# A change to a kernel

A Trainium2 kernel in raw Bass for eight cores. Each change is traced through the code before it is run; then its result is given, and at the end why.

## The inputs

The reference program's inputs, by name, type and shape, before any split over the cores:

~~~text
x: float32 [8, 64, 256, 4]
x_txt: int32 [8, 77]
L0_tok_Wq_w: float32 [64, 64]
L0_tok_Wq_b: float32 [64]
L0_tok_Wk_w: float32 [64, 64]
L0_tok_Wk_b: float32 [64]
L0_tok_Wv_w: float32 [64, 64]
L0_tok_Wv_b: float32 [64]
L0_tok_w_bias: float32 [256, 256]
L0_tok_out_w: float32 [256, 256]
L0_tok_out_b: float32 [256]
L0_tok_ln_g: float32 [256]
L0_tok_ln_b: float32 [256]
L0_tok_local_mask: bool [256, 256]
L0_txt_emb_table: float32 [50257, 64]
L0_txt_conv_w: float32 [3, 64, 64]
L0_txt_conv_b: float32 [64]
L0_txt_spos0: float32 [64, 64]
L0_txt_spos1: float32 [64, 64]
L0_attn_q_proj_weight: float32 [256, 256]
L0_attn_k_proj_weight: float32 [256, 256]
L0_attn_v_proj_weight: float32 [256, 256]
L0_attn_o_proj_weight: float32 [256, 256]
L0_ffn_w_gate: int32 [768, 256]
L0_ffn_w_up: int32 [768, 256]
L0_ffn_w_down: int32 [256, 768]
~~~

## The kernel

This version passes the check below. Parts that the changes do not touch are left out, as marked.

~~~python
from contextlib import ExitStack
import numpy as np
import concourse.bass as bass
from concourse import mybir
CORES = 8
F, L, H4 = 64, 256, 4
MODEL = H4 * F
T = 77
S = L + T
HEADS, HD = 16, 16
HIDDEN = 768
P = 128
CH = MODEL // P
HC = HIDDEN // P
TILES = [(0, P), (P, P), (2 * P, T)]
QT = S // 3
# ... lines 17 to 20 left out
SB = -(-S // 32)
EPS = 1e-5
MASKED = -1e30
# ... lines 24 to 26 left out
STK = 64
GROUPS = HEADS // 4
# ... lines 29 to 49 left out
def place(unit):
    kind, pr, f = unit
    if kind == "P":
        return (0, 3)[pr]
    if kind == "M":
        return 1 if f else (0, 2)[pr % 2]
    return (2, 0)[(pr + f + (pr == HPAIRS - 1)) % 2]
def read_out(unit):
    kind, pr, f = unit
    return {"P": ("low_ready", 2 * pr + 2), "M": ("row_max", 2 * pr + f + 1),
            "T": ("exp_done", 3 * pr + 2 * f + 1)}[kind]
FFN_ORDER = (2, 0, 1)
def build(nc, x_mix, x_flat, tokens, pos, wkvq, wbt, maskt, outw, rows3,
          emb, convw, spos, wqkv_t, wo_t, select, shift_rows, wgu, wd, out):
    f32, bf16, f16 = mybir.dt.float32, mybir.dt.bfloat16, mybir.dt.float16
    i32, u8 = mybir.dt.int32, mybir.dt.uint8
    ALU, ACT, AX = mybir.AluOpType, mybir.ActivationFunctionType, mybir.AxisListType
    ctx = ExitStack()
    with ctx:
# ... lines 69 to 76 stand in the diff
        half = sb("half", [P, 1])
        resid = sb("resid", [P, 3, MODEL])
        tok_sb = sb("tok_sb", [T, 1], i32)
        pos_sb = sb("pos_sb", [T, F])
        emb_sb = sb("emb_sb", [T, F])
        conv_sb = sb("conv_sb", [F + 1, 3, F])
        spos_sb = sb("spos_sb", [P, F])
        xcT = sb("xcT", [F + 1, T + 2])
        selx = sb("selx", [T, 2, F])
        smx = sb("smx", [T, 2])
        ssum = sb("ssum", [T, 2])
        srec = sb("srec", [T, 2])
        selT = sb("selT", [P, T])
        xs = sb("xs", [P, 2, 2, P])
        xf = sb("xf", [P, 2, MODEL])
        xfb = sb("xfb", [P, 2, MODEL])
        wkvq_sb = sb("wkvq_sb", [P, 5 * F + 1])
        pick = sb("pick", [P, P], bf16)
        bias_parts = sb("bias_parts", [P, 2 * F], bf16)
        bias_rest = sb("bias_rest", [P, 2 * F])
# ... lines 97 to 101 left out
        outw_sb = sb("outw_sb", [P, CH, MODEL])
        rows_sb = sb("rows_sb", [P, 3, MODEL])
        ekv = sb("ekv", [P, 2, 2, MODEL])
        tq = sb("tq", [P, CH, L])
        sg = sb("sg", [P, CH, L])
        rden = sb("rden", [P, CH, L])
# ... lines 108 to 115 stand in the diff
        sel_sb = sb("sel_sb", [P, 4, 4, P], f16)
        shift_sb = sb("shift_sb", [P, 1])
        xln = sb("xln", [P, 3, MODEL])
# ... lines 119 to 121 left out
        KS = sb("KS", [P, HPAIRS, S + S % 2], f16)
        V = sb("V", [P, 3, HEADS, 2 * HD])
        mx = sb("mx", [P, HPAIRS, 3, 2])
# ... lines 125 to 134 stand in the diff
        tg = sb("tg", [P, 2, S])
        ag = sb("ag", [P, 2, S])
        hh = sb("hh", [P, 2, S])
        hTh = sb("hTh", [P, HC, S], f16)
        hTl = sb("hTl", [P, HC, S], f16)
        ost = sb("ost", [P, 3, MODEL])
        wgu_sb = sb("wgu_sb", [P, 2, CH, HIDDEN], f16)
        wd_sb = sb("wd_sb", [P, HC, MODEL], f16)
        ones = nc.const_aps.tensor(1.0, [P, 512], bf16)
        PAIRS = [ctx.enter_context(nc.psum_tensor(f"banks{i}", [P, 1024], f32)) for i in range(4)]
        bank = [PAIRS[i // 2][:, 512 * (i % 2):512 * (i % 2) + 512] for i in range(8)]
        VALUES = (bank[0][:, 0:MODEL], bank[1][:, 0:MODEL], bank[7][:, 0:MODEL])
        RES = (bank[2][:, 0:MODEL], bank[5][:, 0:MODEL], bank[6][:, 0:MODEL])
        def stack_bank(u):
            return {0: bank[2:4], 1: bank[4:6]}.get(u[1], (bank[7], bank[7]))["QK".index(u[0])]
        WV = (bank[7], bank[7], bank[3], bank[4])
        MAXIMA = bank[6][:, 0:3 * QTE // 2].bitcast(f16)
        XFT = (bank[7], bank[4], bank[3])
        DEN = ((bank[5], bank[6]), (bank[0], bank[1]))
        NUM = (bank[7], bank[2])
        ROWS = (slice(0, F), slice(F, P))
        def by_head(a):
            return a.rearrange("p (q r d) -> p r q d", q=2, r=2)
# ... lines 158 to 176 stand in the diff
        names += [f"stacks_{pr}" for pr in range(HPAIRS) if pr not in BY_TENSOR]
        s = {n: ctx.enter_context(nc.semaphore(n)) for n in names}
        block = ctx.enter_context(nc.Block())
        @block.sync
        def _(sp):
            def load(dst, src, name):
                sp.dma_start(dst, src).then_inc(s[name], 16)
# ... lines 184 to 186 left out
            load(pos_sb[:, :], pos, "loaded_text")
            load(conv_sb[:, :, :], convw, "loaded_text")
            load(rows_sb[:, :, :], rows3, "loaded_rows")
            load(xf[:, :, :], x_flat, "loaded_xf")
            load(outw_sb[:, :, :], outw, "loaded_outw")
            load(spos_sb[:, :], spos, "loaded_text")
            load(shift_sb[:, :], shift_rows, "loaded_shift")
            sp.wait_ge(s["gathered"], 16)
# ... lines 195 to 198 left out
            for pr in range(HPAIRS):
                if pr in BY_TENSOR:
                    continue
                c, row = pr // 4, 2 * HD * (pr % 4)
                for halved, parts in (("high_ready", ((QS, q_hi, (0, 1)), (KS, k_hi, (0, 2)))),
                                      ("low_ready", ((QS, q_lo, (2,)), (KS, k_lo, (1,))))):
                    for qk, (stack, src, slots) in enumerate(parts):
                        sp.wait_ge(s[halved], 2 * c + qk + 1)
                        for slot in slots:
                            sp.dma_start(stack[slot:P:4, pr, 0:S], src[row:row + 2 * HD, c, :]) \
# ... lines 209 to 213 left out
            sp.dma_start(out[2 * P:S, :], ost[0:T, 2, :]).then_inc(s["out_stored"], 16)
            sp.wait_ge(s["out_stored"], 32)
        @block.gpsimd
# ... lines 217 to 236 stand in the diff
                g.tensor_tensor(xfb[:, t, :], xf[:, t, :], rows_sb[:, 0, :], ALU.add).then_inc(s["xfb_ready"], 1)
            def gate(t, c):
# ... lines 239 to 270 stand in the diff
                    pool.wait_ge(s["mt_tr"], pr - 1)
                m = mx[0:QT, pr, :, :]
                hi, lo = (mhl[0:QT, pr % 2, :, :].rearrange("p t (e w) -> p t e w", e=2)[:, :, :, 3 + 4 * n]
                          for n in range(2))
                g.tensor_scalar(hi, m, -1.0 / BIG, None, ALU.mult).then_inc(s["maxima_ready"], 1)
                pool.wait_ge(s["maxima_ready"], 3 * pr + 1)
                g.tensor_scalar(mbig[0:QT, :, :], hi, BIG, None, ALU.mult).then_inc(s["maxima_ready"], 1)
                pool.wait_ge(s["maxima_ready"], 3 * pr + 2)
                g.tensor_tensor(lo, m, mbig[0:QT, :, :], ALU.add).then_inc(s["maxima_ready"], 1)
            for u in UNITS:
                kind, pr, f = u
                if kind == "M" and f == 1:
                    split_max(pr)
                if kind != "T":
                    continue
                for kt in ((0,), (1, 2))[f]:
                    rows = TILES[kt][1]
                    pool.wait_ge(s["exp_done"], 3 * pr + kt + 1)
                    blk = probs[0:rows, pr, :, QOFF[kt]:QOFF[kt] + rows]
# ... lines 290 to 296 stand in the diff
        @block.scalar
        def _(act):
            a = nc.scalar
# ... lines 300 to 304 left out
            a.copy(bias_parts[:, :], wkvq_sb[:, 3 * F:5 * F]).then_inc(s["bias_split"], 1)
            a.activation(half_bq[:, :], wkvq_sb[:, 5 * F:5 * F + 1], ACT.Copy, scale=0.5).then_inc(s["half_bias"], 1)
# ... lines 307 to 311 left out
            a.activation(ew[:, :, :], wbm[:, :, :], ACT.Exp).then_inc(s["ew_ready"], 1)
            act.wait_ge(s["q_mm"], 1)
            act.wait_ge(s["half_bias"], 1)
# ... lines 315 to 321 stand in the diff
            act.wait_ge(s["loaded_shift"], 16)
            act.wait_ge(s["stack_zeros"], 1)
            a.activation(KS[:, 1:HPAIRS, :], QS[:, 1:HPAIRS, :], ACT.Identity, bias=shift_sb[:, 0:1]) \
                .then_inc(s["stack_consts"], 1)
            act.wait_ge(s["text_tr"], 1)
            act.wait_ge(s["dve_consts"], 2)
            a.copy(xcT[0:F, 2:T + 2], bank[5][0:F, 0:T]).then_inc(s["text_act"], 1)
            text = resid[0:T, 2, :].rearrange("p (k w f) -> p k w f", k=2, w=2)
            act.wait_ge(s["text_mm"], 1)
            a.copy(text[:, 1, 0, :], bank[6][0:T, 0:F]).then_inc(s["text_act"], 1)
            act.wait_ge(s["text_shifted"], 1)
            a.activation(selx[:, :, :], selx[:, :, :], ACT.Exp).then_inc(s["text_act"], 1)
            act.wait_ge(s["text_tr"], 2)
            a.copy(selT[:, :], bank[5][:, P:P + T]).then_inc(s["text_act"], 1)
            act.wait_ge(s["text_step"], 4)
            act.wait_ge(s["text_mm"], 2)
            for k, src in enumerate((bank[6][0:T, F:2 * F], bank[5][0:T, L:L + F])):
                a.activation(text[:, k, 1, :], src, ACT.Copy, scale=srec[:, k:k + 1]).then_inc(s["text_act"], 1)
            for n in range(2):
                t0, rows = TILES[n]
# ... lines 342 to 344 left out
            def high_halves(pr):
                for qk, dst in enumerate((q_hi, k_hi)):
                    act.wait_ge(s["qk_mm"], 2 * pr + qk + 1)
                    a.copy(dst[:, pr, :], PAIRS[(0, 3)[pr]][:, 512 * qk:512 * qk + S]).then_inc(s["high_ready"], 1)
# ... lines 349 to 363 left out
            act.wait_ge(s["zeros_ready"], 3)
            for u in UNITS:
# ... lines 366 to 374 left out
                elif kind == "T":
                    pair = PAIRS[place(u)]
                    act.wait_ge(s["st_mm"], 2 * pr + f + 1)
                    for kt in ((0,), (1, 2))[f]:
                        rows, off = TILES[kt][1], (0, 0, QW[1])[kt]
                        a.activation(probs[0:rows, pr, :, QOFF[kt]:QOFF[kt] + QW[kt]],
                                     pair[0:rows, :].rearrange("p (e w) -> p e w", e=2)[:, :, off:off + QW[kt]],
                                     ACT.Exp, scale=HD ** -0.5).then_inc(s["exp_done"], 1)
            for n, t in enumerate(FFN_ORDER):
                t0, rows = TILES[t]
# ... lines 385 to 387 left out
            act.wait_ge(s["ffn_applied"], len(TILES))
            for t, (_, rows) in enumerate(TILES):
                a.copy(resid[0:rows, t, :], RES[t][0:rows, :]).then_inc(s["resid_kept"], 1)
            for c in range(HC + 1):
                if c < HC:
# ... lines 393 to 395 left out
                    a.activation(tg[:, c % 2, :], GATE_UP[c % 2][0][:, 0:S], ACT.Tanh, scale=0.5 / 127.0) \
# ... lines 397 to 400 left out
            for n, r in enumerate(LAST):
# ... lines 402 to 404 left out
        def _(dve):
            v = nc.vector
            v.memset(pick[:, :], 0.0).then_inc(s["dve_consts"], 1)
            dve.wait_ge(s["dve_consts"], 1)
            for row in (0, F, F + 32):
# ... lines 410 to 415 stand in the diff
            dve.wait_ge(s["loaded_wkvq"], 16)
            dve.wait_ge(s["bias_split"], 1)
            v.tensor_tensor(bias_rest[F:P, :], bias[F:P, :], bias_parts[F:P, :], ALU.subtract) \
                .then_inc(s["bias_split"], 1)
            dve.wait_ge(s["bias_split"], 2)
            v.tensor_tensor(bias_parts[F:P, :], bias[F:P, :], bias_parts[F:P, :], ALU.subtract) \
                .then_inc(s["bias_split"], 1)
# ... lines 423 to 429 stand in the diff
            for t in range(2):
                dve.wait_ge(s["ek_ready"], t + 1)
                v.tensor_tensor(by_head(ekv[:, t, 0, :]), by_head(ekv[:, t, 1, :]), keys_values(t, 1), ALU.mult).then_inc(s["ekv_ready"], 1)
            xe_x1 = resid[0:T, 2, :].rearrange("p (k w f) -> p k w f", k=2, w=2)
            def average(t, c):
                r = slice(P * t, P * t + P)
                dve.wait_ge(s["num_mm"], t + 1)
                dve.wait_ge(s["gate_by_den"], CH * t + c + 1)
                v.tensor_tensor(yT[:, c, r], gd[:, c, r], NUM[t][:, P * c:P * c + P], ALU.mult).then_inc(s["y_ready"], 1)
            def invert(t, c):
# ... lines 440 to 455 stand in the diff
                def sums(self, t, src):
                    rows = TILES[t][1]
                    v.bn_stats(self.st[0:rows, t, :], src).then_inc(s[self.name + "_bn"], 1)
                def moments(self, t, count):
                    rows = TILES[t][1]
                    dve.wait_ge(s[self.name + "_bn"], count)
                    v.bn_aggr(self.mv[0:rows, t, :], self.st[0:rows, t, :]).then_inc(s[self.name + "_aggr"], 1)
                def add_eps(self, t, tiles):
                    rows = TILES[t][1]
                    dve.wait_ge(s[self.name + "_aggr"], tiles)
                    v.tensor_scalar(self.ve[0:rows, t:t + 1], self.mv[0:rows, t, 1:2], EPS, None, ALU.add) \
                        .then_inc(s[self.name + "_eps"], 1)
                def apply(self, t, count, src, dst):
                    rows = TILES[t][1]
# ... lines 470 to 524 stand in the diff
                          XT[2][:, 0:CH * P].rearrange("p (c w) -> p c w", c=CH)[:, :, 0:rows]) \
                .then_inc(s["xt_copied_last"], 1)
            def low_halves(c):
                pair = PAIRS[(0, 3)[c]]
                for qk, (hi, lo) in enumerate(((q_hi, q_lo), (k_hi, k_lo))):
                    dve.wait_ge(s["high_ready"], 2 * c + qk + 1)
                    v.tensor_tensor(lo[:, c, :], pair[:, 512 * qk:512 * qk + S], hi[:, c, :], ALU.subtract) \
                        .then_inc(s["low_ready"], 1)
            def row_max(u, pair):
                _, pr, f = u
                dve.wait_ge(s["row_max_mm"], 2 * pr + f + 1)
                both = pair[0:QT, :].rearrange("p (e w) -> p e w", e=2)
                for t, off in (((0, 0), (1, QT)), ((2, 0),))[f]:
                    last = v.tensor_reduce(mx[0:QT, pr, t, :], both[:, :, off:off + QT * (t + 1)], axis=AX.X,
                                           op=ALU.max)
                last.then_inc(s["row_max"], 1)
            def shift_queries(pr):
                dve.wait_ge(s["mt_tr"], pr + 1)
# ... lines 543 to 567 stand in the diff
            for u in UNITS:
                kind, pr, f = u
                if kind == "M":
                    row_max(u, PAIRS[place(u)])
                    if u == ("M", 1, 1):
# ... lines 573 to 601 stand in the diff
                dve.wait_ge(s["oproj_mm"], parts)
                ffn.sums(t, attended(t))
            def low_half(n):
                t0, rows = TILES[FFN_ORDER[n]]
                dve.wait_ge(s["fx_hi"], n + 1)
                v.tensor_tensor(xfl[:, :, t0:t0 + rows],
                                XFT[n][:, 0:CH * P].rearrange("p (c w) -> p c w", c=CH)[:, :, 0:rows],
                                xfh[:, :, t0:t0 + rows], ALU.subtract).then_inc(s["fx_lo"], 1)
            ffn_sums(2, 1)
            ffn.moments(2, 1)
            ffn_sums(0, 2)
            ffn.add_eps(2, 1)
            ffn.moments(0, 2)
            ffn_sums(1, 3)
            ffn.add_eps(0, 2)
# ... lines 617 to 624 left out
            for c in range(HC):
                gate, up = GATE_UP[c % 2]
                dve.wait_ge(s["tanh_done"], c + 1)
                v.scalar_tensor_tensor(out=ag[:, c % 2, :], in0=tg[:, c % 2, :], scalar=1.0, in1=gate[:, 0:S],
                                       op0=ALU.add, op1=ALU.mult).then_inc(s["a_ready"], 1)
# ... lines 630 to 641 left out
            for t, (_, rows) in enumerate(TILES):
                dve.wait_ge(s["down_mm"], t + 1)
                v.scalar_tensor_tensor(out=ost[0:rows, t, :], in0=DOWN[t][0:rows, 0:MODEL],
                                       scalar=1.0 / (127.0 * HSCALE), in1=resid[0:rows, t, :],
                                       op0=ALU.mult, op1=ALU.add).then_inc(s["final_ready"], 1)
        @block.tensor
        def _(pe):
            mm, tr = nc.tensor.matmul, nc.tensor.transpose
# ... lines 650 to 674 left out
            def average(dst, nd, t, c):
                for kt in range(2):
                    last = mm(dst, ekv[:, kt, nd, P * c:P * c + P], ew[:, kt, P * t:P * t + P],
                              start=(kt == 0), stop=(kt == 1))
                return last
            def denominators(t):
                for c in range(CH):
                    average(DEN[t][c][:, 0:P], 1, t, c).then_inc(s["den_mm"], 1)
            def numerators(t):
                for c in range(CH):
                    last = average(NUM[t][:, P * c:P * c + P], 0, t, c)
# ... lines 686 to 688 left out
            denominators(0)
            pe.wait_ge(s["ekv_ready"], 2)
# ... lines 691 to 697 stand in the diff
                pe.wait_ge(s["xfb_ready"], t + 1)
                mm(bank[3 + t][:, 0:MODEL], ident[:, :], xfb[:, t, :], start=True, stop=False)
                for c in range(CH):
                    pe.wait_ge(s["y_ready"], CH * t + c + 1)
                    last = mm(bank[3 + t][:, 0:MODEL], yT[:, c, P * t:P * t + P], outw_sb[:, c, :],
                              start=False, stop=(c == CH - 1))
                last.then_inc(s["mixout_mm"], 1)
            pe.wait_ge(s["loaded_outw"], 16)
            mixer_out(0)
            pe.wait_ge(s["text_act"], 1)
            for tap in range(3):
                last = mm(bank[6][0:T, 0:F], xcT[:, tap:tap + T], conv_sb[:, tap, :], start=(tap == 0), stop=(tap == 2))
            last.then_inc(s["text_mm"], 1)
            pe.wait_ge(s["tq_ready"], 1)
            mixer_out(1)
            pe.wait_ge(s["text_act"], 3)
            tr(bank[5][:, P:P + T], selx[:, :, :].rearrange("p k f -> p (k f)"), ident[0:T, 0:T]) \
                .then_inc(s["text_tr"], 1)
            pe.wait_ge(s["text_act"], 4)
            for k, dst in enumerate((bank[6][0:T, F:2 * F], bank[5][0:T, L:L + F])):
                last = mm(dst, selT[F * k:F * k + F, :], spos_sb[F * k:F * k + F, :], start=True, stop=True)
            last.then_inc(s["text_mm"], 1)
            keep_warm(bank[7], WARM_NORM[0])
            def project(dst, qk, c, t0, cols):
                for kc in range(CH):
                    last = mm(dst[:, t0:t0 + cols], wqkv_sb[:, qk, kc, P * c:P * c + P], xlnT[:, kc, t0:t0 + cols],
                              start=(kc == 0), stop=(kc == CH - 1))
                return last
            def values(t, kc):
                t0, rows = TILES[t]
                dst = VALUES[t]
                last = mm(dst[0:rows, :], xlnT[:, kc, t0:t0 + rows], wqkv_sb[:, 2, kc, :], start=(kc == 0),
                          stop=(kc == CH - 1), skip_group_check=True)
                if kc == CH - 1:
                    last.then_inc(s["v_mm"], 1)
            pe.wait_ge(s["loaded_qkv"], 16)
            def columns(n):
                pe.wait_ge(s["att_applied"], n + 1)
                rows = TILES[n][1]
                for c in range(CH):
                    last = tr(XT[n][:, P * c:P * c + rows], xln[0:rows, n, P * c:P * c + P], ident[0:rows, 0:rows])
                last.then_inc(s["xt_tr"], 1)
            def first_projections(n, qk):
                if n < 2:
                    pe.wait_ge(s["xt_copied"], n + 1)
                else:
                    pe.wait_ge(s["xt_copied_last"], 1)
# ... lines 745 to 764 stand in the diff
                pe.wait_ge(s["high_ready"], 2 * c + qk + 1)
                mm(dst[:, 0:S], sel_sb[:, pr % 4, 2 * qk, :], hi[:, c, :], start=True, stop=False)
                pe.wait_ge(s["low_ready"], 2 * c + qk + 1)
                mm(dst[:, 0:S], sel_sb[:, pr % 4, 2 * qk + 1, :], lo[:, c, :], start=False, stop=True) \
                    .then_inc(s["stack_mm"], 1)
            def scores_by_query(u, pair):
# ... lines 771 to 777 left out
                for n, (t, off) in enumerate((((0, 0), (1, QT)), ((2, 0),))[f]):
                    for e in range(2):
# ... lines 780 to 793 stand in the diff
                pe.wait_ge(s["maxima_ready"], 3 * pr + 3)
                if pr:
                    pe.wait_ge(s["shifted"], pr)
                else:
                    pe.wait_ge(s["low_ready"], 4)
                for t in range(3):
                    last = tr(MAXIMA[:, QTE * t:QTE * t + QT], mhl[0:QT, pr % 2, t, :],
                              ident_h[0:QT, 0:QT])
                last.then_inc(s["mt_tr"], 1)
            def scores_by_key(u, pair):
                _, pr, f = u
                pe.wait_ge(s["shifted"], pr + 1)
                for n, kt in enumerate(((0,), (1, 2))[f]):
                    t0, rows = TILES[kt]
# ... lines 808 to 812 left out
                last.then_inc(s["st_mm"], 1)
            def weighted_values(u):
                _, g, kt = u
                t0, rows = TILES[kt]
                pe.wait_ge(s["selected"], 3 * (2 * g + 1) + kt + 1)
                for j in range(4):
                    last = mm(WV[g][32 * j:32 * j + 32, t0:S], V[0:rows, kt, 4 * g + j, :],
                              probs[0:rows, 2 * g + j // 2, j % 2, QOFF[kt]:QOFF[kt] + QW[kt]],
                              start=(kt == 0), stop=(kt == len(TILES) - 1), skip_group_check=True)
                if kt == len(TILES) - 1:
                    last.then_inc(s["pv_mm"], 1)
            def residual_tokens(f):
                for t in ((0, 1), (2,))[f]:
                    rows = TILES[t][1]
                    mm(RES[t][0:rows, :], ident[0:rows, 0:rows], resid[0:rows, t, :], start=True, stop=False,
                       skip_group_check=True)
            def out_projection(g, f):
# ... lines 830 to 841 stand in the diff
                if kind in "PMT":
                    before = holder.get(place(u))
                    if before and before[:2] != u[:2]:
                        name, value = read_out(before)
# ... lines 846 to 852 stand in the diff
                    if pr >= 3:
                        pe.wait_ge(s["stacked"], 2 * BY_TENSOR.index(pr) + "QK".index(kind) - 1)
                    stack(pr, "QK".index(kind), stack_bank(u))
                elif kind == "M":
                    if u == ("M", 2, 0):
                        pe.wait_ge(s["v_ready"], 2)
                    scores_by_query(u, PAIRS[place(u)])
                elif kind == "X":
                    maxima_to_rows(u)
                elif kind == "T":
                    scores_by_key(u, PAIRS[place(u)])
                elif kind == "W":
                    if pr == 2:
                        pe.wait_ge(s["stacked"], 2 * len(BY_TENSOR) - 1)
                    values(pr, f)
                elif kind == "V":
# ... lines 869 to 875 stand in the diff
                        pe.wait_ge(s["exp_done"], 3 * HPAIRS - 2)
                    weighted_values(u)
                elif kind == "F":
                    keep_warm(bank[6], pr)
                elif kind == "R":
                    if f == 0:
                        pe.wait_ge(s["row_max"], 2 * HPAIRS)
                        pe.wait_ge(s["exp_done"], 3 * HPAIRS - 2)
                    else:
                        pe.wait_ge(s["shifted"], HPAIRS)
                    residual_tokens(f)
                elif kind == "O":
                    out_projection(pr, f)
            keep_warm(bank[0], WARM_FFN)
# ... lines 890 to 896 left out
            def first_chunk(n, x, halved):
                t0, rows = TILES[FFN_ORDER[n]]
# ... lines 899 to 908 left out
            pe.wait_ge(s["loaded_ffw"], 32)
# ... lines 910 to 921 left out
            for c in range(1, HC + 3):
                if c < HC:
# ... lines 924 to 926 left out
                    if c == 1:
                        pe.wait_ge(s["resid_kept"], len(TILES))
# ... lines 929 to 931 left out
                if c >= 3:
                    k = c - 3
                    def down(x, t):
                        t0, rows = TILES[t]
# ... lines 936 to 949 left out
def kernel(**inputs):
# ... lines 951 to 975 left out
    shared = dict(
# ... lines 977 to 986 left out
        wgu=np.stack([halves(x["L0_ffn_w_gate"]), halves(x["L0_ffn_w_up"])], 1),
# ... lines 988 to 998 left out
    for core in range(CORES):
# ... lines 1000 to 1008 left out
~~~

## The check

Each version is built for the chip and then run in the instruction-level simulator with its race detector on. The run must end, and the outputs must be finite and agree with the reference within bounds. A version can fail by a data race, a semaphore race, a deadlock, NaN or inf, wrong values, a read of memory that it has not written, or a refusal by the build. The simulator fills memory that was never written with NaN and refuses most reads of bytes that still belong to an earlier tile.

## Change 1, to the kernel above

~~~diff
--- before.py
+++ after.py
@@ -69,8 +69,8 @@
         def sb(name, shape, dt=f32):
             return ctx.enter_context(nc.sbuf_tensor(name, shape, dt))
         ident = sb("ident", [P, P])
-        identb = sb("identb", [P, P], bf16)
-        causal = sb("causal", [P, QT], bf16)
+        eye = sb("eye", [P, 2, QT], bf16)
+        causal = sb("causal", [P, 2, QT], bf16)
         ident_h = sb("ident_h", [P, P], f16)
         wake = sb("wake", [1, 1])
         nhalf = sb("nhalf", [P, 2])
@@ -108,8 +108,8 @@
         gd = sb("gd", [P, CH, L])
         yT = sb("yT", [P, CH, L])
         hg = sb("hg", [P, 2, MODEL])
-        st_m, mv_m, ve_m, rs_m = sb("st_m", [P, 2, 6]), sb("mv_m", [P, 2, 2]), sb("ve_m", [P, 2]), sb("rs_m", [P, 2])
-        st_a, mv_a, ve_a, rs_a = sb("st_a", [P, 3, 6]), sb("mv_a", [P, 3, 2]), sb("ve_a", [P, 3]), sb("rs_a", [P, 3])
+        st_m, st_a = sb("st_m", [P, 2, 6]), sb("st_a", [P, 3, 6])
+        mv_x, ve_x, rs_x = sb("mv_x", [P, 5, 2]), sb("ve_x", [P, 5]), sb("rs_x", [P, 5])
         st_f, mv_f, ve_f, rs_f = sb("st_f", [P, 3, 6]), sb("mv_f", [P, 3, 2]), sb("ve_f", [P, 3]), sb("rs_f", [P, 3])
         wqkv_sb = sb("wqkv_sb", [P, 3, CH, MODEL])
         wo_sb = sb("wo_sb", [P, 2, MODEL])
@@ -125,10 +125,10 @@
         mbig = sb("mbig", [P, 3, 2])
         mhl = sb("mhl", [P, 2, 3, P], f16)
         probs = sb("probs", [P, HPAIRS, 2, PW])
-        denT = sb("denT", [P, SB * 32])
-        denr = sb("denr", [P, 2, SB, 2])
-        scale = sb("scale", [P, SB * 32])
-        oh = sb("oh", [P, GROUPS, S])
+        turned = sb("turned", [P, 2, SB, 32])
+        inverse = sb("inverse", [P, 2, SB])
+        weighed = sb("weighed", [P, 2, SB, 32])
+        oh = sb("oh", [P, 2, SB * 32])
         xlnf = sb("xlnf", [P, 3, MODEL])
         xfh = sb("xfh", [P, CH, S], f16)
         xfl = sb("xfl", [P, CH, S], f16)
@@ -158,19 +158,21 @@
         def keys_values(t, kv):
             return PAIRS[t].rearrange("p (r z q w d) -> p r z q w d", r=2, z=2, q=2, w=2)[:, :, 0, :, kv, :]
         LAST = (slice(0, P), slice(P, S))
-        LAST_HEADS = (slice(2 * P, S), slice(0, 2 * P))
+        MIX_AT, ATT_AT = (0, 2), (1, 3, 4)
+        STEPS = ((0, 1), (1, 3), (3, 5))
+        LAST_BLOCKS = ((2 * P // 32, SB), (0, 2 * P // 32))
         GATE_UP = (bank[0:2], bank[4:6])
         DOWN = (bank[2], bank[3], bank[6])
         XT = bank[3:6]
         names = """loaded_tok loaded_x loaded_x_rest loaded_wkvq loaded_wb loaded_mask xfb_ready loaded_text loaded_xf loaded_rows
-        loaded_outw loaded_qkv loaded_sel loaded_shift loaded_wo loaded_ffw consts_ready zeros_ready stack_zeros gathered
+        loaded_outw loaded_qkv loaded_sel loaded_shift loaded_wo loaded_ffw consts_ready mask_consts zeros_ready stack_zeros gathered
         dve_consts picked bias_split half_bias mix_consts ew_ready
         kv_mm q_mm ek_ready ekv_ready tq_ready sg_ready den_mm num_mm den_inverse gate_by_den y_ready mixout_mm
-        mix_bn mix_aggr mix_eps mix_gain mix_rstd resid_ready text_step text_shifted text_tr text_mm text_act
-        att_bn att_aggr att_eps att_rstd att_applied
+        mix_bn mix_aggr mix_gain eps_ready rstd_ready resid_ready text_step text_shifted text_tr text_mm text_act
+        att_bn att_aggr att_applied
         xt_tr xt_copied xt_copied_last qk_mm high_ready low_ready stack_consts stack_mm first_queries stacked
         v_mm v_ready row_max_mm row_max maxima_ready
-        mt_tr shifted st_mm exp_done selected pv_mm norm_steps normed joined oproj_mm resid_kept
+        mt_tr shifted st_mm exp_done selected pv_mm sums_turned sums_inverted weighed joined oproj_mm resid_kept
         ffn_bn ffn_aggr ffn_eps ffn_rstd ffn_applied fxt_tr
         fx_hi fx_lo gate_mm up_mm tanh_done a_ready h_ready h_hi h_lo h_last h_hi_last h_lo_last
         down_mm final_ready out_stored""".split()
@@ -217,20 +219,29 @@
         def _(pool):
             g = nc.gpsimd
             g.memset(ident[:, :], 0.0).then_inc(s["consts_ready"], 1)
-            g.memset(identb[:, :], 0.0).then_inc(s["consts_ready"], 1)
-            g.memset(causal[:, :], 0.0).then_inc(s["consts_ready"], 1)
             g.memset(ident_h[:, :], 0.0).then_inc(s["consts_ready"], 1)
-            pool.wait_ge(s["consts_ready"], 4)
-            for m in (ident, identb, ident_h):
+            pool.wait_ge(s["consts_ready"], 2)
+            for m in (ident, ident_h):
                 g.affine_select(out=m[:, :], in_=m[:, :], compare_op=ALU.not_equal, fill=1.0, base=0,
                                 pattern=[[-1, P]], channel_multiplier=1).then_inc(s["consts_ready"], 1)
-            g.affine_select(out=causal[:, :], in_=causal[:, :], compare_op=ALU.is_ge, fill=MASKED, base=0,
-                            pattern=[[-1, QT]], channel_multiplier=1).then_inc(s["consts_ready"], 1)
             g.memset(nhalf[:, :], -0.5)
             g.memset(half[:, :], 0.5).then_inc(s["consts_ready"], 1)
             pool.wait_ge(s["loaded_tok"], 16)
             g.indirect_dma_start(emb_sb[:, :], None, emb, bass.IndirectOffsetOnAxis(tok_sb[:, 0:1], 0)) \
                 .then_inc(s["gathered"], 16)
+            g.memset(V[:, :, :, :], 0.0).then_inc(s["zeros_ready"], 1)
+            pool.wait_ge(s["zeros_ready"], 1)
+            for b in range(2):
+                g.memset(V.rearrange("p t (c b j) w -> p t c b j w", b=2, j=4)[:, :, :, b, :, HD * (1 - b)], 1.0) \
+                    .then_inc(s["zeros_ready"], 1)
+            g.memset(eye[:, :, :], 0.0).then_inc(s["mask_consts"], 1)
+            g.memset(causal[:, :, :], 0.0).then_inc(s["mask_consts"], 1)
+            pool.wait_ge(s["mask_consts"], 2)
+            for r in ROWS:
+                g.affine_select(out=eye[r, :, :], in_=eye[r, :, :], compare_op=ALU.not_equal, fill=1.0, base=0,
+                                pattern=[[F, 2], [-1, QT]], channel_multiplier=1).then_inc(s["mask_consts"], 1)
+                g.affine_select(out=causal[r, :, :], in_=causal[r, :, :], compare_op=ALU.is_ge, fill=MASKED, base=0,
+                                pattern=[[F, 2], [-1, QT]], channel_multiplier=1).then_inc(s["mask_consts"], 1)
             def biased_input(t):
                 pool.wait_ge(s["loaded_xf"], 16)
                 pool.wait_ge(s["loaded_rows"], 16)
@@ -239,32 +250,30 @@
                 pool.wait_ge(s["den_inverse"], CH * t + c + 1)
                 r = slice(P * t, P * t + P)
                 g.tensor_tensor(gd[:, c, r], rden[:, c, r], sg[:, c, r], ALU.mult).then_inc(s["gate_by_den"], 1)
-            def inverse_root(name, t, count, ve, rs):
+            def inverse_roots(n):
+                pool.wait_ge(s["eps_ready"], n + 1)
+                a, b = STEPS[n]
+                g.tensor_tensor(rs_x[:, a:b], ve_x[:, a:b], nhalf[:, 0:b - a], ALU.pow).then_inc(s["rstd_ready"], 1)
+            def ffn_inverse_root(t, count):
                 rows = TILES[t][1]
-                pool.wait_ge(s[name + "_eps"], count)
-                g.tensor_tensor(rs[0:rows, t:t + 1], ve[0:rows, t:t + 1], nhalf[0:rows, 0:1], ALU.pow) \
-                    .then_inc(s[name + "_rstd"], 1)
+                pool.wait_ge(s["ffn_eps"], count)
+                g.tensor_tensor(rs_f[0:rows, t:t + 1], ve_f[0:rows, t:t + 1], nhalf[0:rows, 0:1], ALU.pow) \
+                    .then_inc(s["ffn_rstd"], 1)
             biased_input(0)
             pool.wait_ge(s["sg_ready"], 1)
             gate(0, 0)
             gate(0, 1)
+            biased_input(1)
             gate(1, 0)
             gate(1, 1)
-            biased_input(1)
-            inverse_root("mix", 0, 1, ve_m, rs_m)
-            pool.dma_start(wgu_sb[:, :, :, :], wgu).then_inc(s["loaded_ffw"], 16)
+            inverse_roots(0)
             pool.wait_ge(s["text_step"], 2)
             g.tensor_tensor(selx[:, :, :], resid[0:T, 2, :].rearrange("p (k w f) -> p k w f", k=2, w=2)[:, :, 0, :],
                             smx[:, :].unsqueeze(2).to_broadcast([T, 2, F]), ALU.subtract).then_inc(s["text_shifted"], 1)
-            inverse_root("mix", 1, 2, ve_m, rs_m)
+            pool.dma_start(wgu_sb[:, :, :, :], wgu).then_inc(s["loaded_ffw"], 16)
+            inverse_roots(1)
             pool.dma_start(wd_sb[:, :, :], wd).then_inc(s["loaded_ffw"], 16)
-            for t in range(3):
-                inverse_root("att", t, t + 1, ve_a, rs_a)
-            g.memset(V[:, :, :, :], 0.0).then_inc(s["zeros_ready"], 1)
-            pool.wait_ge(s["zeros_ready"], 1)
-            for b in range(2):
-                g.memset(V.rearrange("p t (c b j) w -> p t c b j w", b=2, j=4)[:, :, :, b, :, HD * (1 - b)], 1.0) \
-                    .then_inc(s["zeros_ready"], 1)
+            inverse_roots(2)
             def split_max(pr):
                 pool.wait_ge(s["row_max"], 2 * pr + 2)
                 if pr >= 2:
@@ -290,7 +299,7 @@
                     g.affine_select(out=blk, in_=blk, compare_op=ALU.is_ge, fill=0.0, base=0,
                                     pattern=[[0, 2], [1, rows]], channel_multiplier=-1).then_inc(s["selected"], 1)
             for n, t in enumerate(FFN_ORDER):
-                inverse_root("ffn", t, n + 1, ve_f, rs_f)
+                ffn_inverse_root(t, n + 1)
             for c in range(HC - 1):
                 pool.wait_ge(s["h_hi"], c + 1)
                 g.tensor_tensor(hTl[:, c, :], hh[:, c % 2, :], hTh[:, c, :], ALU.subtract).then_inc(s["h_lo"], 1)
@@ -315,7 +324,7 @@
             a.activation(tq[:, :, :], bank[4].rearrange("p (c l) -> p c l", c=CH), ACT.Tanh,
                          bias=half_bq[:, 0:1], scale=0.5) \
                 .then_inc(s["tq_ready"], 1)
-            act.wait_ge(s["consts_ready"], 9)
+            act.wait_ge(s["consts_ready"], 5)
             act.wait_ge(s["tq_ready"], 1)
             a.activation(sg[:, :, :], tq[:, :, :], ACT.Identity, bias=half[:, 0:1], scale=0.5) \
                 .then_inc(s["sg_ready"], 1)
@@ -410,6 +419,7 @@
                 v.memset(pick[row:row + 1, :], 1.0).then_inc(s["picked"], 1)
             v.memset(xcT[0:F, 0:2], 0.0)
             v.memset(xcT[F:F + 1, :], 1.0).then_inc(s["dve_consts"], 1)
+            v.memset(mv_x[:, :, :], 1.0).then_inc(s["dve_consts"], 1)
             v.memset(mhl[:, :, :, :], 0.0).then_inc(s["dve_consts"], 1)
             v.memset(QS[:, 1:HPAIRS, :], 0.0).then_inc(s["stack_zeros"], 1)
             bias = wkvq_sb[:, 3 * F:5 * F]
@@ -423,7 +433,6 @@
             dve.wait_ge(s["bias_split"], 3)
             v.tensor_tensor(bias_parts[F + 32:P, :], bias_rest[F + 32:P, :], bias_parts[F + 32:P, :], ALU.subtract) \
                 .then_inc(s["bias_split"], 1)
-            v.memset(denr[:, :, :, :], 0.0).then_inc(s["dve_consts"], 1)
             dve.wait_ge(s["loaded_wb"], 16)
             dve.wait_ge(s["loaded_mask"], 16)
             v.tensor_tensor(wbm[:, :, :], wb_sb[:, :, :], mask_sb[:, :, :], ALU.mult).then_inc(s["mix_consts"], 1)
@@ -440,16 +449,6 @@
                 dve.wait_ge(s["den_mm"], CH * t + c + 1)
                 v.reciprocal(rden[:, c, P * t:P * t + P], DEN[t][c][:, 0:P]) \
                     .then_inc(s["den_inverse"], 1)
-            invert(0, 0)
-            invert(0, 1)
-            average(0, 0)
-            average(0, 1)
-            dve.wait_ge(s["loaded_text"], 48)
-            dve.wait_ge(s["gathered"], 16)
-            v.scalar_tensor_tensor(out=xe_x1[:, 0, 0, :], in0=emb_sb[:, :], scalar=float(F) ** 0.5, in1=pos_sb[:, :],
-                                   op0=ALU.mult, op1=ALU.add).then_inc(s["text_step"], 1)
-            invert(1, 0)
-            invert(1, 1)
             class Norm:
                 def __init__(self, name, st, mv, ve, rs):
                     self.name, self.st, self.mv, self.ve, self.rs = name, st, mv, ve, rs
@@ -470,55 +469,82 @@
                     dve.wait_ge(s[self.name + "_rstd"], count)
                     v.tensor_scalar(dst[0:rows, t, :], src, self.mv[0:rows, t, 0:1], self.rs[0:rows, t:t + 1],
                                     ALU.subtract, ALU.mult).then_inc(s[self.name + "_applied"], 1)
-            mix = Norm("mix", st_m, mv_m, ve_m, rs_m)
-            att = Norm("att", st_a, mv_a, ve_a, rs_a)
-            ffn = Norm("ffn", st_f, mv_f, ve_f, rs_f)
-            def mixed(t):
-                return bank[3 + t][:, 0:MODEL]
+            def mix_sums(t):
+                dve.wait_ge(s["mixout_mm"], t + 1)
+                v.bn_stats(st_m[:, t, :], bank[3 + t][:, 0:MODEL]).then_inc(s["mix_bn"], 1)
+            def mix_moments(t):
+                dve.wait_ge(s["mix_bn"], t + 1)
+                v.bn_aggr(mv_x[:, MIX_AT[t], :], st_m[:, t, :]).then_inc(s["mix_aggr"], 1)
             def gain(t):
                 dve.wait_ge(s["mix_aggr"], t + 1)
-                v.scalar_tensor_tensor(out=hg[:, t, :], in0=mixed(t), scalar=mv_m[:, t, 0:1], in1=rows_sb[:, 1, :],
-                                       op0=ALU.subtract, op1=ALU.mult).then_inc(s["mix_gain"], 1)
+                v.scalar_tensor_tensor(out=hg[:, t, :], in0=bank[3 + t][:, 0:MODEL], scalar=mv_x[:, MIX_AT[t], 0:1],
+                                       in1=rows_sb[:, 1, :], op0=ALU.subtract, op1=ALU.mult).then_inc(s["mix_gain"], 1)
             def shift(t):
-                dve.wait_ge(s["mix_rstd"], t + 1)
+                dve.wait_ge(s["rstd_ready"], t + 1)
                 dve.wait_ge(s["mix_gain"], t + 1)
-                v.scalar_tensor_tensor(out=resid[:, t, :], in0=hg[:, t, :], scalar=rs_m[:, t:t + 1],
+                v.scalar_tensor_tensor(out=resid[:, t, :], in0=hg[:, t, :], scalar=rs_x[:, MIX_AT[t]:MIX_AT[t] + 1],
                                        in1=rows_sb[:, 2, :], op0=ALU.mult, op1=ALU.add).then_inc(s["resid_ready"], 1)
-            dve.wait_ge(s["mixout_mm"], 1)
-            mix.sums(0, mixed(0))
-            mix.moments(0, 1)
-            mix.add_eps(0, 1)
+            def att_sums(t):
+                rows = TILES[t][1]
+                if t < 2:
+                    dve.wait_ge(s["resid_ready"], t + 1)
+                else:
+                    dve.wait_ge(s["text_act"], 6)
+                v.bn_stats(st_a[0:rows, t, :], resid[0:rows, t, :]).then_inc(s["att_bn"], 1)
+            def att_moments(t):
+                rows = TILES[t][1]
+                dve.wait_ge(s["att_bn"], t + 1)
+                v.bn_aggr(mv_x[0:rows, ATT_AT[t], :], st_a[0:rows, t, :]).then_inc(s["att_aggr"], 1)
+            def add_eps(n, mix_count, att_count):
+                dve.wait_ge(s["mix_aggr"], mix_count)
+                if att_count:
+                    dve.wait_ge(s["att_aggr"], att_count)
+                a, b = STEPS[n]
+                v.tensor_scalar(ve_x[:, a:b], mv_x[:, a:b, 1], EPS, None, ALU.add).then_inc(s["eps_ready"], 1)
+            def att_apply(t):
+                rows, at = TILES[t][1], ATT_AT[t]
+                dve.wait_ge(s["rstd_ready"], 3 if t else 2)
+                v.tensor_scalar(xln[0:rows, t, :], resid[0:rows, t, :], mv_x[0:rows, at, 0:1], rs_x[0:rows, at:at + 1],
+                                ALU.subtract, ALU.mult).then_inc(s["att_applied"], 1)
+            invert(0, 0)
+            invert(0, 1)
+            average(0, 0)
+            dve.wait_ge(s["loaded_text"], 48)
+            dve.wait_ge(s["gathered"], 16)
+            v.scalar_tensor_tensor(out=xe_x1[:, 0, 0, :], in0=emb_sb[:, :], scalar=float(F) ** 0.5, in1=pos_sb[:, :],
+                                   op0=ALU.mult, op1=ALU.add).then_inc(s["text_step"], 1)
+            average(0, 1)
+            invert(1, 0)
+            invert(1, 1)
             average(1, 0)
+            mix_sums(0)
+            mix_moments(0)
             average(1, 1)
+            add_eps(0, 1, 0)
             gain(0)
             dve.wait_ge(s["text_act"], 2)
             v.tensor_reduce(smx[:, :], xe_x1[:, :, 0, :], axis=AX.X, op=ALU.max).then_inc(s["text_step"], 1)
             shift(0)
-            dve.wait_ge(s["mixout_mm"], 2)
-            mix.sums(1, mixed(1))
-            dve.wait_ge(s["resid_ready"], 1)
-            att.sums(0, resid[:, 0, :])
-            mix.moments(1, 2)
-            att.moments(0, 1)
-            mix.add_eps(1, 2)
-            att.add_eps(0, 1)
-            gain(1)
+            mix_sums(1)
+            att_sums(0)
             dve.wait_ge(s["text_act"], 3)
             v.tensor_reduce(ssum[:, :], selx[:, :, :], axis=AX.X, op=ALU.add).then_inc(s["text_step"], 1)
-            shift(1)
+            mix_moments(1)
+            att_moments(0)
+            add_eps(1, 2, 1)
+            gain(1)
             dve.wait_ge(s["text_step"], 3)
             v.reciprocal(srec[:, :], ssum[:, :]).then_inc(s["text_step"], 1)
-            att.apply(0, 1, resid[:, 0, :], xln)
-            dve.wait_ge(s["resid_ready"], 2)
-            att.sums(1, resid[:, 1, :])
-            att.moments(1, 2)
-            att.add_eps(1, 2)
-            dve.wait_ge(s["text_act"], 6)
-            att.sums(2, resid[0:T, 2, :])
-            att.moments(2, 3)
-            att.add_eps(2, 3)
-            att.apply(1, 2, resid[:, 1, :], xln)
-            att.apply(2, 3, resid[0:T, 2, :], xln)
+            shift(1)
+            att_apply(0)
+            att_sums(1)
+            att_sums(2)
+            att_moments(1)
+            att_moments(2)
+            add_eps(2, 2, 3)
+            att_apply(1)
+            att_apply(2)
+            ffn = Norm("ffn", st_f, mv_f, ve_f, rs_f)
             t0, rows = TILES[2]
             dve.wait_ge(s["xt_tr"], 3)
             v.tensor_copy(xlnT[:, :, t0:t0 + rows],
@@ -543,25 +569,27 @@
                 q3 = QS[:, pr, 0:S].rearrange("p (t w) -> p t w", t=3)
                 v.tensor_tensor(q3, q3, MAXIMA.rearrange("p (t w) -> p t w", t=3)[:, :, 0:QT], ALU.add) \
                     .then_inc(s["shifted"], 1)
-            def gather_sums(g):
+            def turn(g):
                 dve.wait_ge(s["pv_mm"], g + 1)
-                v.transpose(denT[:, :], WV[g][:, 0:32 * SB]).then_inc(s["norm_steps"], 1)
+                if g >= 2:
+                    dve.wait_ge(s["weighed"], g - 1)
+                v.transpose(turned[:, g % 2, :, :], WV[g][:, 0:32 * SB].rearrange("p (b c) -> p b c", c=32)) \
+                    .then_inc(s["sums_turned"], 1)
             def invert_sums(g):
-                dve.wait_ge(s["norm_steps"], 3 * g + 1)
-                v.reciprocal(denr[:, g % 2, :, g % 2],
-                             denT[:, :].rearrange("p (b c) -> p b c", c=32)[:, :, HD * (1 - g % 2)]) \
-                    .then_inc(s["norm_steps"], 1)
-            def spread_inverses(g):
-                dve.wait_ge(s["norm_steps"], 3 * g + 2)
-                v.transpose(scale[:, :], denr[:, g % 2, :, :].unsqueeze(3).to_broadcast([P, SB, 2, HD])) \
-                    .then_inc(s["norm_steps"], 1)
-            def normalise(g):
-                dve.wait_ge(s["norm_steps"], 3 * g + 3)
-                for r in (slice(0, S),) if g < GROUPS - 1 else LAST_HEADS:
-                    v.tensor_tensor(oh[:, g, r], scale[:, r], WV[g][:, r], ALU.mult).then_inc(s["normed"], 1)
-            def join(g, r, count):
-                dve.wait_ge(s["normed"], count)
-                v.tensor_tensor(oh[:, g, r], oh[:, g, r], oh[:, g + 1, r], ALU.add).then_inc(s["joined"], 1)
+                dve.wait_ge(s["sums_turned"], g + 1)
+                v.reciprocal(inverse[:, g % 2, :], turned[:, g % 2, :, HD * (1 - g % 2)]) \
+                    .then_inc(s["sums_inverted"], 1)
+            def weigh(g):
+                dve.wait_ge(s["sums_inverted"], g + 1)
+                b = HD * (g % 2)
+                v.tensor_tensor(weighed[:, g // 2, :, b:b + HD], turned[:, g % 2, :, b:b + HD],
+                                inverse[:, g % 2, :].unsqueeze(2).to_broadcast([P, SB, HD]), ALU.mult) \
+                    .then_inc(s["weighed"], 1)
+            def turn_back(c, blocks):
+                dve.wait_ge(s["weighed"], 2 * c + 2)
+                b0, b1 = blocks
+                v.transpose(oh[:, c, 32 * b0:32 * b1].rearrange("p (b c) -> p b c", c=32),
+                            weighed[:, c, b0:b1, :]).then_inc(s["joined"], 1)
             low_halves(0)
             dve.wait_ge(s["stack_mm"], 1)
             v.tensor_copy(QS[:, 0, 0:S], bank[2][:, 0:S]).then_inc(s["first_queries"], 1)
@@ -573,29 +601,25 @@
                         low_halves(1)
                     if u == ("M", 6, 0):
                         invert_sums(0)
-                    elif u == ("M", 6, 1):
-                        spread_inverses(0)
                     if f == 1 and pr:
                         shift_queries(pr - 1)
                     if u == ("M", 5, 1):
-                        gather_sums(0)
+                        turn(0)
                     elif u == ("M", 6, 1):
-                        normalise(0)
+                        weigh(0)
                     elif u == ("M", 7, 1):
-                        gather_sums(1)
+                        turn(1)
                 elif u == ("X", HPAIRS - 1, 0):
                     shift_queries(pr)
                     invert_sums(1)
-                    spread_inverses(1)
-                    normalise(1)
-                    join(0, slice(0, S), 2)
+                    weigh(1)
+                    turn_back(0, (0, SB))
             for g in (2, 3):
-                gather_sums(g)
+                turn(g)
                 invert_sums(g)
-                spread_inverses(g)
-                normalise(g)
-            for n, r in enumerate(LAST_HEADS):
-                join(2, r, GROUPS + n)
+                weigh(g)
+            for blocks in LAST_BLOCKS:
+                turn_back(1, blocks)
             def attended(t):
                 return RES[t][0:TILES[t][1], :]
             def ffn_sums(t, parts):
@@ -691,7 +715,7 @@
             numerators(0)
             denominators(1)
             numerators(1)
-            pe.wait_ge(s["consts_ready"], 8)
+            pe.wait_ge(s["consts_ready"], 4)
             pe.wait_ge(s["text_step"], 1)
             tr(bank[5][0:F, 0:T], resid[0:T, 2, 0:F], ident[0:T, 0:T]).then_inc(s["text_tr"], 1)
             def mixer_out(t):
@@ -745,20 +769,20 @@
                 last = project(PAIRS[0][:, 512 * qk:512 * qk + S], qk, 0, *TILES[n])
                 if n == 2:
                     last.then_inc(s["qk_mm"], 1)
+            def projections(c, t, qk):
+                last = project(PAIRS[3][:, 512 * qk:512 * qk + S], qk, c, *TILES[t])
+                if t == 2:
+                    last.then_inc(s["qk_mm"], 1)
             columns(0)
             keep_warm(bank[7], WARM_NORM[1])
             first_projections(0, 0)
+            first_projections(0, 1)
             columns(1)
-            first_projections(0, 1)
+            projections(1, 0, 0)
             columns(2)
             for n in range(1, 3):
                 for qk in range(2):
                     first_projections(n, qk)
-            def projections(c, t):
-                for qk in range(2):
-                    last = project(PAIRS[3][:, 512 * qk:512 * qk + S], qk, c, *TILES[t])
-                    if t == 2:
-                        last.then_inc(s["qk_mm"], 1)
             def stack(pr, qk, dst):
                 hi, lo = ((q_hi, q_lo), (k_hi, k_lo))[qk]
                 c = pr // 4
@@ -780,14 +804,15 @@
                         dst, r = pair[0:QT, 512 * e:512 * e + 512], slice(STK * e, STK * e + STK)
                         mm(dst[:, off:off + QT * (t + 1)], QS[r, pr, QT * t:QT * t + QT], KS[r, pr, 0:QT * (t + 1)],
                            start=(n == 0), stop=False, skip_group_check=True)
-                for e in range(2):
-                    dst = pair[0:QT, 512 * e:512 * e + S]
-                    if f == 0:
-                        at = dst.rearrange("p (b w) -> p b w", b=3)[:, 0:3:2, :]
-                        mask = causal[0:QT, :].unsqueeze(1).to_broadcast([QT, 2, QT])
-                    else:
-                        at, mask = dst[:, 2 * QT:S], causal[0:QT, :]
-                    last = mm(at, identb[0:QT, 0:QT], mask, start=False, stop=True, skip_group_check=True)
+                for h in range(2):
+                    for e in range(2):
+                        dst, r = pair[0:QT, 512 * e:512 * e + S], slice(STK * e, STK * e + STK)
+                        if f == 0:
+                            at = dst.rearrange("p (b w) -> p b w", b=3)[:, 0:3:2, :]
+                            mask = causal[r, h, :].unsqueeze(1).to_broadcast([STK, 2, QT])
+                        else:
+                            at, mask = dst[:, 2 * QT:S], causal[r, h, :]
+                        last = mm(at, eye[r, h, :], mask, start=False, stop=(h == 1), skip_group_check=True)
                 last.then_inc(s["row_max_mm"], 1)
             def maxima_to_rows(u):
                 pr = u[1]
@@ -830,12 +855,13 @@
                 pe.wait_ge(s["joined"], 3 - f if g else 1)
                 for t in ((0, 1), (2,))[f]:
                     t0, rows = TILES[t]
-                    last = mm(RES[t][0:rows, :], oh[:, g, t0:t0 + rows], wo_sb[:, g // 2, :], start=False,
+                    last = mm(RES[t][0:rows, :], oh[:, g // 2, t0:t0 + rows], wo_sb[:, g // 2, :], start=False,
                               stop=(g == 2), skip_group_check=True)
                     if g == 2:
                         last.then_inc(s["oproj_mm"], 1)
             pe.wait_ge(s["loaded_sel"], 16)
             pe.wait_ge(s["loaded_wo"], 16)
+            pe.wait_ge(s["mask_consts"], 6)
             holder = {0: ("P", 0, 2)}
             for u in UNITS:
                 kind, pr, f = u
@@ -846,7 +872,9 @@
                         pe.wait_ge(s[name], value)
                     holder[place(u)] = u
                 if kind == "P":
-                    projections(pr, f)
+                    for qk in range(2):
+                        if (f, qk) != (0, 0):
+                            projections(pr, f, qk)
                 elif kind in "QK":
                     if pr == 3:
                         pe.wait_ge(s["low_ready"], 4)
@@ -869,7 +897,7 @@
                     if pr == 0:
                         pe.wait_ge(s["v_ready"], 3)
                     elif pr == 1:
-                        pe.wait_ge(s["normed"], 1)
+                        pe.wait_ge(s["sums_turned"], 1)
                     elif pr == 2:
                         pe.wait_ge(s["row_max"], 2 * HPAIRS)
                     else:
~~~

### Trace

1. Hunks in order.
- SBUF: `identb` out, `eye` [P,2,QT] in, `causal` gains an axis; mix/att `mv`, `ve`, `rs` merge into `mv_x`, `ve_x`, `rs_x`; `denT`, `denr`, `scale` become `turned`, `inverse`, `weighed`; `oh` becomes [P,2,352].
- Names: `MIX_AT`, `ATT_AT`, `STEPS`, `LAST_BLOCKS`; semaphores `mask_consts`, `eps_ready`, `rstd_ready`, `sums_turned`, `sums_inverted`, `weighed` replace six others.
- Pool: constants split, V fill moved early, gates reordered, three `inverse_roots`.
- ACT: `consts_ready` 9 becomes 5.
- DVE: `mv_x` memset, reordered norms, new softmax normalisation.
- PE: waits 8 to 4; early projection into bank 6; mask matmul split by `h`; `oh[:, g // 2]`; `mask_consts` 6; `sums_turned` 1.

2. Counts of the constants. `consts_ready` gets 2 memsets, 2 selects and `half`, total 5. PE's 4 covers `ident` and `ident_h`; ACT's 5 covers `half`. `mask_consts` gets 2 + 4 = 6, as PE waits. `zeros_ready` stays 1 + 2 = 3. `dve_consts`: pick 1, xcT 2, `mv_x` 3, mhl 4; ACT's wait for 2 still means xcT. `nhalf` has no increment; Pool passes `sg_ready`, which ACT raises after `consts_ready` 5, raised by the later `half` memset on Pool. Closed for the printed lines.

3. Is the split mask right? S = 333, QT = 111. For each 64-row half the select value is p + 64h − j, with p taken from the start of the operand. `eye` is 1 where j = p + 64h: h=0 gives rows 0..63, h=1 gives 64..110 from p 0..46, and p 47..63 stay zero. `causal` is −1e30 where k > p + 64h. The sum over h of eyeᵀ·causal is −1e30 for k > i, once per i; the unused rows contribute 0 times a finite number. If the channel index counted from physical partition 0, the upper half would be wrong; the Trainium skill does not say, and operand-relative is the reading under which both halves use `base=0`. This remains a small residual risk.

4. PSUM side of the mask. Scores for `e` use rows 64e..64e+63 and write the `e` bank; the mask now uses the same `r`. So each bank is written from one row tile only, which suits the Trainium skill's PSUM page on row tiles colliding in one bank. Within a bank, `start` is only on the first score matmul; the masks add with `start=False`. For f=0, blocks 0 and 2 are columns 0..110 and 222..332, the diagonals of t=0 and t=1; for f=1, 222..332. The broadcast [64,2,111] fits. Closed.

5. Norm slots. mix uses 0, 2; att uses 1, 3, 4. STEPS (0,1): mix 0. (1,3): att 0 and mix 1. (3,5): att 1 and 2. `add_eps(0,1,0)`, `(1,2,1)`, `(2,2,3)` wait for exactly those aggregates. `shift(0)` waits `rstd_ready` 1, `shift(1)` 2, `att_apply(0)` 2, the others 3: all match. Slot 4 is written for rows 0..76 by `bn_aggr` but `add_eps(2)` reads all 128; rows 77..127 come from the memset to 1.0, so nothing is unwritten. Is that memset ordered on DVE? DVE later waits `bias_split` 2, raised by a DVE instruction behind the memset on its strict FIFO, and that wait puts it earlier. `nhalf[:, 0:b-a]` is at most 2 wide. Closed.

6. Deadlock walk through the start. DVE: invert(0,·), average(0,0), text step 1, average(0,1), invert(1,·), average(1,0), `mix_sums(0)`. That last waits `mixout_mm` 1; PE needs y_ready 2, xfb_ready 1 and text_step 1, all given earlier. Pool does biased_input(0), gates 0, biased_input(1), gates 1; gate(1,1) needs den_inverse 4, before any average(1,·). average(1,1) then gives y_ready 4 for mixer_out(1). `add_eps(0)` gives eps_ready 1; Pool gives rstd 1 before waiting text_step 2. `smx` needs text_act 2, which follows text_mm 1 after mixer_out(0). shift(0) proceeds. text_act 3 needs text_shifted, which Pool issues after text_step 2. Then eps_ready 2, rstd 2, text_step 4, text_act 6, then the third step. No cycle.

7. Early `projections(1, 0, 0)` writes bank 6, columns 0..127. ACT reads bank 6 at text_act 2 and again at text_act 5 (columns 64..127). Could the matmul overtake that read? PE issues it after `columns(1)`, which waits `att_applied` 2. DVE reaches `att_apply(1)` only after `att_sums(2)` waited `text_act` 6. Ordered. `xlnT` tile 0 was awaited by `first_projections(0, 0)`. `first_projections(0, 1)` into bank 1, now before `columns(1)`: its last printed reader is `invert(1,1)`, done before att_applied 1. Closed.

8. Does unit P skip properly? `(f, qk) != (0, 0)` drops exactly the projection already made; qk_mm increments still come at t=2, Q then K. Pair 3 is used by no M or T unit; X into bank 6 waits `low_ready` 4. An F unit writes bank 6; UNITS is left out, so its place cannot be read.

9. Softmax layout. V holds values at w = 16b and ones at 16(1−b). The 32×32 transpose puts query s at partition 32j + s%32, block s//32, channel w. The denominator is `turned[..., HD * (1 - g % 2)]`, the values `b:b+HD` with b = 16(g%2): matching. Even and odd groups fill the two halves of `weighed[:, g // 2]`, so one transpose back gives head rows 32j + w, what the old join of two groups gave. `oh[:, g // 2]` and `wo_sb[:, g // 2]` agree.

10. Columns 333..351. SB = 11, so the transpose reads 352 columns, as the old one did. The 19 extra queries become rows 13..31 of each partition block in block 10, and after turning back land at oh columns 333..351. Projection reads up to 332. A strange value there cannot cross, since each query has its own row and its own inverse. Closed.

11. Normalisation order. turn(2) waits weighed 1, turn(3) weighed 2: the turned and inverse slots are free. turn_back(0) waits 2, turn_back(1) waits 4. `joined` becomes 1, then 2 for blocks 8..10 (columns 256..351), then 3. out_projection waits 1, then 2 for tile 2, 3 for tiles 0 and 1: matches. WV[0] and WV[1] share bank 7; only `turn(0)` now reads it, so `sums_turned` 1 is the right gate, and it comes at M 5,1, earlier than the old one. Later users of banks 3, 4, 7 (XFT) follow the output projection, thus the turns.

12. Operands and space. The transposes are fp32 on DVE, PSUM to SBUF and SBUF to SBUF, shapes equal. `weigh` has both SBUF inputs starting at partition 0. Pool touches SBUF only. Growth is under 1 KiB per partition.

13. Weighing. Counts, slots and layout all close. The riskiest new access is the early write of bank 6, closed by `dve.wait_ge(s["text_act"], 6)` ahead of `att_apply(1)` and PE's `att_applied` 2. What remains is the select's channel origin and unprinted lines. The forecast is a pass.

Verdict before the run: it passes the check (chance of passing: 85 in 100).

### Result

The version failed with a data race.

~~~text
RaceCondition: Serialization hazard (Pool instruction with Q7 core 4 reading SBUF partitions 64-79 then Pool instruction with Q7 core 0 reading SBUF partitions 64-79): the earlier instruction completes at semaphore $120 >= 16 and engine Pool has only waited for $120 >= 0 when the current instruction issues; two Q7 cores both reading, or both writing, the same 16 SBUF partitions at the same time can corrupt data and hang the Pool engine (seen on trn2 hardware). Make the Pool engine wait for the earlier instruction's completion before it issues the current one.
Earlier instruction:
I-128 :  PL DMACopy out=[dt.float32@emb_sb_set:[[64, 77], [1, 64]]] in=[dt.float32@in_emb_set:[[64, 50257], [1, 64]], dt.int32@tok_sb_set:[[1, 77], [1, 1]], R[Pool_last_index_126]] queue=qPoolDynamic mode=Copy oob_is_err=True cce_op=AluOpType.bypass single_packet=False ant_dge_precooked=False  update:S[gathered]+=16
Current instruction:
I-142 :  PL TensorScalarAffineSelect out=[dt.bfloat16@eye_set+14208:[[222, 64], [1, 222]]] in=[R[Pool_val_1065353216_143], dt.bfloat16@eye_set+14208:[[222, 64], [1, 222]]] base=0 pattern=[[64, 2], [-1, 111]] channel_multiplier=1 compare_op=AluOpType.not_equal fill_value=nan  update:S[mask_consts]++1
~~~

## Trying a fix

The message names two reads of SBUF partitions 64-79: by Q7 core 4 in the `emb_sb` gather, which reads 77 rows of `tok_sb`, and by core 0 in an `eye` select. `ROWS[1]` starts its operand at partition 64, and Pool counts its cores from there. The gather completes at `gathered` 16; Pool has waited for 0. The new `for r in ROWS` selects set this off. The same slip threatens `biased_input(0)` after them, where core 4 returns to partitions 64-79. The repair here fences both ends: `gathered` 16, `zeros_ready` 3 and every constant before, `mask_consts` 6 after. The `nhalf` memset has no increment; one makes `consts_ready` end at 6. The halves restart the select's count, so waits preserve the layout.

~~~diff
--- before.py
+++ after.py
@@ -225,5 +225,5 @@
                 g.affine_select(out=m[:, :], in_=m[:, :], compare_op=ALU.not_equal, fill=1.0, base=0,
                                 pattern=[[-1, P]], channel_multiplier=1).then_inc(s["consts_ready"], 1)
-            g.memset(nhalf[:, :], -0.5)
+            g.memset(nhalf[:, :], -0.5).then_inc(s["consts_ready"], 1)
             g.memset(half[:, :], 0.5).then_inc(s["consts_ready"], 1)
             pool.wait_ge(s["loaded_tok"], 16)
@@ -238,4 +238,7 @@
             g.memset(causal[:, :, :], 0.0).then_inc(s["mask_consts"], 1)
             pool.wait_ge(s["mask_consts"], 2)
+            pool.wait_ge(s["consts_ready"], 6)
+            pool.wait_ge(s["zeros_ready"], 3)
+            pool.wait_ge(s["gathered"], 16)
             for r in ROWS:
                 g.affine_select(out=eye[r, :, :], in_=eye[r, :, :], compare_op=ALU.not_equal, fill=1.0, base=0,
@@ -243,4 +246,5 @@
                 g.affine_select(out=causal[r, :, :], in_=causal[r, :, :], compare_op=ALU.is_ge, fill=MASKED, base=0,
                                 pattern=[[F, 2], [-1, QT]], channel_multiplier=1).then_inc(s["mask_consts"], 1)
+            pool.wait_ge(s["mask_consts"], 6)
             def biased_input(t):
                 pool.wait_ge(s["loaded_xf"], 16)
@@ -325,5 +329,5 @@
                          bias=half_bq[:, 0:1], scale=0.5) \
                 .then_inc(s["tq_ready"], 1)
-            act.wait_ge(s["consts_ready"], 5)
+            act.wait_ge(s["consts_ready"], 6)
             act.wait_ge(s["tq_ready"], 1)
             a.activation(sg[:, :, :], tq[:, :, :], ACT.Identity, bias=half[:, 0:1], scale=0.5) \
~~~

Pool now finishes every earlier full-height instruction before the shifted selects, and finishes the selects before its next full-height read. None of the new waits needs a later Pool instruction, so no cycle arises. `consts_ready` totals 2 + 2 + 2 = 6, ACT's wait follows it, and PE's 4 still means both identities. The remaining risk is a second fault that the first one hid, perhaps in the early projection, the new transposes or a line left out; a pass is likelier. Chance of passing: 80 in 100.

The patched version passed the check.

The pass bears out that the fault was of the kind named, and nothing else failed under the check. The fences went in together, so it does not show which other pairs would have been reported had only `gathered` 16 been added. The patched version was not run on a chip. The patch cures the fault and keeps both mask halves. Pool now holds the selects, and all behind them, until the gather lands; placing the selects and the `mask_consts` 6 fence ahead of the gather should avoid that. The `zeros_ready` 3 and `consts_ready` 6 waits, the `nhalf` increment and the `mask_consts` 6 fence were not tested alone.

## Why change 1 failed

The rule that decides is the message's: two Q7 cores that both read, or both write, the same 16 partitions need a Pool wait on the earlier instruction's completion. Different tensors do not help. Before change 1 the printed Pool compute operands start at partition 0, so each group of 16 partitions kept one core. The hazard is real on trn2; whether the old `mask_consts` 2 wait covers it there was not run.

The trace in hindsight. Step 2 counted `mask_consts` (2 + 4 = 6) and closed. Step 3 did ask about the two 64-row halves, but only where the select's channel index starts, a question of values. Step 12 then closed Pool with "Pool touches SBUF only". No step asked which Q7 core serves each partition when an operand starts at 64, or what stands before and after the new selects on Pool.

The printed code showed the shifted start and the missing wait. The warning in the Trainium skill's GPSIMD page that consecutive Pool instructions are no barrier between cores pointed there, though it speaks of stale reads; the both-reading rule is the message's.

The other counts recheck for the failing version: five `consts_ready`, which the patched version makes six, six `mask_consts`, and 626 bytes of growth per partition, so step 12's "under 1 KiB" holds. The residual risk named in step 3 was the wrong one, and so was step 13's "riskiest new access", the early write of bank 6. Step 11's "only `turn(0)` now reads it" holds for group 0's sums alone, since `turn(1)` reads bank 7 through `WV[1]`; the gate it checked is still right.

To carry over. When Pool instructions start at a partition other than 0, map each Q7 core to its partitions for them and for the Pool instructions before and after, an indirect DMA's index read included. Where two cores both read, or both write, the same 16 partitions, look for a Pool wait that guarantees the earlier instruction's completion.
